# A change to a kernel

A Trainium2 kernel in Tile. Each change is traced through the code before it is run; then its result is given, and at the end why.

## The inputs

From the reference program:

~~~python
kernel_name = 'mk_perceiver_d1_seqx_r2_a373e8'
~~~

The reference program's inputs, by name, type and shape:

~~~text
x: float32 [8, 64, 512]
ctx_1024: float32 [8, 1601, 512]
mask_BxS2_if0: int32 [8, 1601]
L0_xattn_Wk: float32 [512, 512]
L0_xattn_bk: float32 [512]
L0_xattn_Wv: float32 [512, 512]
L0_xattn_bv: float32 [512]
L0_xattn_Wq: float32 [512, 512]
L0_xattn_bq: float32 [512]
L0_xattn_Woff: float32 [80, 512]
L0_xattn_boff: float32 [80]
L0_xattn_Wo: float32 [512, 512]
L0_xattn_bo: float32 [512]
L0_attn_log_A: float32 [512]
L0_attn_W_B: float32 [512, 512]
L0_attn_b_B: float32 [512]
L0_attn_W_C: float32 [512, 512]
L0_attn_b_C: float32 [512]
L0_attn_W_D: float32 [512, 512]
L0_attn_b_D: float32 [512]
L0_attn_log_dt: float32 [1]
L0_ffn_router_weight: float32 [16, 512]
L0_ffn_router_bias: float32 [16]
L0_ffn_w_gate: float32 [16, 256, 512]
L0_ffn_w_up: float32 [16, 256, 512]
L0_ffn_w_down: float32 [16, 512, 256]
~~~

## The kernel

This version passes the check below. Parts that the changes do not touch are left out, as marked.

~~~python
import math
from contextlib import ExitStack
import ml_dtypes
import numpy as np
import concourse.bass as bass
import concourse.bacc as bacc
import concourse.tile as tile
from concourse import mybir
from concourse.bass_utils import run_bass_kernel_spmd
from concourse.masks import make_identity
from concourse._compat import with_exitstack
F32 = mybir.dt.float32
F32R = mybir.dt.float32r
BF16 = mybir.dt.bfloat16
F16 = mybir.dt.float16
I32 = mybir.dt.int32
U32 = mybir.dt.uint32
AF = mybir.ActivationFunctionType
ALU = mybir.AluOpType
AX = mybir.AxisListType
PSUM = bass.MemoryType.PSUM
P = 128
B, Q, D = 8, 64, 512
T = B * Q
H, HD, NK = 16, 32, 5
S = 1601
NC = D // P
NT = T // P
HT = T // 2
E, I = 16, 256
LO_POS, HI_POS = 96, 1569
NQ = NK * Q
BLOCKS = [3, 3, 3, 2, 2, 2] + [1] * 4 + [0] * 6
ORDER = [0, 6, 1, 7, 2, 8, 3, 9, 4, 5]
UNITS = [r for r in ORDER for _ in range(BLOCKS[r])]
NU = len(UNITS)
FEW = [10, 11, 12, 13]
CAP = 32
FEWAT = [4, 7, 10, 13]
NM = NU + len(FEW)
NOVER = 15
MAGIC = 12582912.0
NBLK = 13
class Work:
    def __init__(self, nc):
        self.nc = nc
    def split(self, hi, lo, src, lo_eng=None, hi_eng=None):
        nc = self.nc
        if hi_eng is None:
            nc.scalar.copy(hi, src)
        else:
            hi_eng.tensor_copy(hi, src)
        return (lo_eng or nc.vector).tensor_tensor(lo, src, hi, ALU.subtract)
    def mm3(self, out, lh, rh, steps, more_follow=False):
        n = len(steps)
        for i, k in enumerate(steps):
            lhi, llo = lh(k)
            rhi, rlo = rh(k)
            last = i == n - 1 and not more_follow
            self.nc.tensor.matmul(out, lhi, rlo, start=(i == 0), stop=False)
            self.nc.tensor.matmul(out, lhi, rhi, start=False, stop=False)
            self.nc.tensor.matmul(out, llo, rhi, start=False, stop=last)
def layernorms(nc, pool, xs, outs, tag, centred=None):
    V = nc.vector
    n = len(xs)
    mv = pool.tile([P, n, 2], F32, name=f"bmv{tag}", tag=f"bmv{n}")
    for i, x in enumerate(xs):
        st = pool.tile([P, 6], F32, name=f"bst{tag}{i}", tag="bst")
# ... lines 69 to 74 left out
    ve = pool.tile([P, n], F32, name=f"ve{tag}", tag=f"ve{n}")
    V.tensor_scalar(ve, mv[:, :, 1], 1e-5, None, ALU.add)
    xh = pool.tile([P, n], F32, name=f"xh{tag}", tag=f"xh{n}")
    V.tensor_scalar(xh, ve, -0.5, None, ALU.mult)
    sh = pool.tile([P, n], I32, name=f"sh{tag}", tag=f"sh{n}")
    V.tensor_scalar(sh, ve.bitcast(I32), 1, None, ALU.arith_shift_right)
    y = pool.tile([P, n], F32, name=f"y{tag}", tag=f"y{n}")
    V.tensor_scalar(y.bitcast(I32), sh, -1.0, 1597463007.0, ALU.mult, ALU.add)
    t = pool.tile([P, n], F32, name=f"t{tag}", tag=f"t{n}")
    for _ in range(3):
        if n == 1:
            V.scalar_tensor_tensor(t, y, y, xh, ALU.mult, ALU.mult)
        else:
            V.tensor_tensor(t, y, y, ALU.mult)
            V.tensor_tensor(t, t, xh, ALU.mult)
        V.scalar_tensor_tensor(y, t, 1.5, y, ALU.add, ALU.mult)
    if not centred:
        for i, x in enumerate(xs):
            V.tensor_scalar(outs[i], x, mv[:, i, 0:1], y[:, i:i + 1], ALU.subtract, ALU.mult)
    return y
@with_exitstack
def tile_perceiver(ctx: ExitStack, tc: tile.TileContext, a, out, dbg=None):
    nc = tc.nc
    wk = Work(nc)
    dbg = dbg or {}
    V = nc.vector
    const = ctx.enter_context(tc.tile_pool(name="const", bufs=1))
    ident = const.tile([P, P], F32, name="ident")
    make_identity(nc, ident)
    x1 = const.tile([P, NT, D], F32, name="x1")
    xv = a["x"].rearrange("(t p) d -> p t d", p=P)
    cones = const.tile([P, 120], F32, name="cones")
    V.memset(cones, 1.0)
    farflag = const.tile([1, 1], I32, name="farflag")
    small = ctx.enter_context(tc.tile_pool(name="small", bufs=4))
    dram = ctx.enter_context(tc.tile_pool(name="dram", bufs=1, space=bass.MemoryType.DRAM))
    xn2d = dram.tile([T, D], F32, name="xn2d")
    ixd = dram.tile([NT, 80, P], F32, name="ixd")
    pools = {}
    def psum(stack, w, n):
        if w:
            pools["w"] = stack.enter_context(tc.tile_pool(name="psW", bufs=w, space=PSUM))
        pools["n"] = stack.enter_context(tc.tile_pool(name="psN", bufs=n, space=PSUM))
    def wide(nm):
        return pools["w"].tile([P, 1024], F32, name=nm, tag="w")
    def narrow(nm):
        return pools["n"].tile([P, 512], F32, name=nm, tag="n")
    def after(first, second):
        tc.add_manual_dep(second.ins, first.ins.name, mybir.DependencyInfo(
            mybir.DependencyClass.NoSync, mybir.DependencyReason.DATA), reason="order")
    def transposed(xn, hi, lo, tt, nm):
        ps = narrow(f"tr{nm}")
        for c in range(NC):
            nc.tensor.transpose(ps[:, c * P:(c + 1) * P], xn[:, c * P:(c + 1) * P], ident)
        v = ps.rearrange("p (c t) -> p c t", c=NC)
        wk.split(hi[:, :, tt * P:(tt + 1) * P], lo[:, :, tt * P:(tt + 1) * P], v)
    def route_constants():
        c = {}
        for nm, sh, dtp in (("rbR", [P, E], F32), ("c_iota", [P, P], F32), ("c_tri", [P, 2, P], BF16),
                            ("c_jlt", [P, 4, 4], F32), ("c_ndg", [P, 4, 4], F32), ("c_tok", [P, NT], F32),
                            ("c_idx", [P, P], F16), ("c_shift", [CAP, 4, P], BF16), ("c_few", [E, P], BF16),
                            ("c_rev", [1, E], BF16), ("c_c16", [P, P], BF16), ("c_rk", [E, 2, P], BF16),
                            ("c_ecol", [E, 1], BF16)):
            c[nm] = rt.tile(sh, dtp, name=nm)
            nc.sync.dma_start(c[nm], a[nm])
        return c
    rt = ctx.enter_context(tc.tile_pool(name="rt", bufs=1))
    pools["r"] = rt
    lg = rt.tile([P, NT, E], F32, name="lg")
    NK4 = NT * 4
    def r_(shape, nm, dtp=F32):
        return pools["r"].tile([P] + shape, dtp, name=nm, tag=nm)
    def route_half(h, rs):
        if h == 0:
            rs.update(sc=r_([NT, E], "scs"), ch=r_([NT, 4, 4], "ch"), oh=r_([NT, 4, E], "oh"),
                      msk=r_([NT, E], "msk", BF16), jblk=r_([NT, E], "jblk"), rank=r_([NT, E], "rank"),
                      posk=r_([NT, 4], "posk"), R=r_([NK4, P], "R", F16))
# ... lines 152 to 154 left out
        def f_(shape, nm, dtp=F32):
            return rt.tile([P] + shape, dtp, name=f"{nm}{h}", tag=f"{nm}{h}")
# ... lines 157 to 189 left out
        with nc.allow_low_precision(reason="sums of four numbers 0 or 1 with at most one 1"):
# ... lines 191 to 198 left out
    def route_places(h, rs):
# ... lines 200 to 205 left out
        tmp = rt.tile([P, 2, 4, E], F32, name=f"tmp{h}", tag=f"tmp{h}")
# ... lines 207 to 212 left out
    def route_order(rs):
        msk, iot, tri = (rs[k] for k in ("msk", "c_iota", "c_tri"))
        pk = wide("key")
# ... lines 216 to 222 left out
        key = rt.tile([E, E + 1], F32, name="key", tag="key")
        V.tensor_copy(key, pk[:E, :E + 1])
        GT = rt.tile([E, E], BF16, name="GT", tag="GT")
# ... lines 226 to 229 left out
        OT = rt.tile([E, E], BF16, name="OT", tag="OT")
        V.tensor_scalar(OT, po[:E, :E], rs["c_tok"][:E, 0:1], -1.0, ALU.subtract, ALU.is_equal)
        OF = rt.tile([E, E], BF16, name="OF", tag="OF")
        V.scalar_tensor_tensor(OF, key[:, :E], 16.0 * (CAP + 1), OT, ALU.is_lt, ALU.mult)
        rc = rt.tile([E, 1], F32, name="rc", tag="rc")
        V.tensor_copy(rc, po[:E, E:E + 1])
        Oc = rt.tile([E, E], BF16, name="Oc", tag="Oc")
# ... lines 237 to 242 left out
        eri = rt.tile([1, E], I32, name="eri", tag="eri")
# ... lines 244 to 247 left out
        rs.update(pb=pb, eri=eri, blk=blk)
    def chosen(rs, un, n, nm):
        tmp = r_([NT, 4, E], "tmp")
        unk = r_([NK4], "unk")
        V.tensor_tensor(tmp, rs["oh"], un[:, :, None, :].to_broadcast([P, NT, 4, E]), ALU.mult)
        V.tensor_reduce(unk, tmp.rearrange("p t k e -> p (t k) e"), axis=AX.X, op=ALU.add)
        UO = r_([NK4, n], f"UO{nm}", F16)
        sh = [P, NK4, n]
        V.tensor_tensor(UO, rs["c_idx"][:, None, 1:n + 1].to_broadcast(sh), unk[:, :, None].to_broadcast(sh),
                        ALU.is_equal)
        return UO
    def slot_tokens(rs, UO, n):
        pt = narrow("slots")
        for i in range(NK4):
            nc.tensor.matmul(pt[:, :n], rs["R"][:, i], UO[:, i], start=(i == 0), stop=(i == NK4 - 1))
        return pt
    def slot_weights(rs, UO, n, nm, before=None):
        sh = [P, NK4, n]
        VW = r_([NK4, 3, n], f"VW{nm}", BF16)
# ... lines 267 to 277 left out
    def summed(s3, sw):
        V.tensor_tensor(sw, s3[:, 0], s3[:, 1], ALU.add)
        V.tensor_tensor(sw, sw, s3[:, 2], ALU.add)
    def scatter_places(tok, sidx, emp):
        V.tensor_scalar(emp, tok, 0.5, 4096.0, ALU.is_lt, ALU.mult)
        return V.scalar_tensor_tensor(sidx, tok, -1.0, emp, ALU.add, ALU.add)
    def route_units(rs):
# ... lines 285 to 292 left out
        UO = chosen(rs, un, NM, "m")
# ... lines 294 to 298 left out
        rs.update(gidx=gidx, UO=UO, tok=tok, tb=tb, last=last)
    def route_weights(rs, before):
        oh, sc, UO, R, tok, gidx = (rs[k] for k in ("oh", "sc", "UO", "R", "tok", "gidx"))
        sidx, sw = rs["sidx"], rs["sw"]
        emp = r_([NU + 1], "emp")
        scatter_places(tok[:, :NU], sidx[:, :NU], emp[:, :NU])
        R1 = r_([NK4, P], "R1", BF16)
        V.tensor_scalar(R1, R, 1.0, None, ALU.min)
        tmp = r_([NT, 4, E], "tmpw")
        after(rs["last"], V.tensor_tensor(tmp, oh, sc[:, :, None, :].to_broadcast([P, NT, 4, E]), ALU.mult))
        wts = r_([NT, 4], "wts")
        wtf = wts.rearrange("p t k -> p (t k)")
        V.tensor_reduce(wtf, tmp.rearrange("p t k e -> p (t k) e"), axis=AX.X, op=ALU.add)
        wsum = r_([NT], "wsum")
        V.tensor_reduce(wsum, wts, axis=AX.X, op=ALU.add)
        V.tensor_scalar(wsum, wsum, 1e-20, None, ALU.add)
        V.reciprocal(wsum, wsum)
        V.tensor_tensor(wts, wts, wsum[:, :, None].to_broadcast([P, NT, 4]), ALU.mult)
        V.tensor_scalar(wts, wts, 2.5, None, ALU.mult)
        wp = r_([3, NK4], "wp", BF16)
        w1 = r_([NK4], "w1")
        V.tensor_copy(wp[:, 0], wtf)
        V.tensor_tensor(w1, wtf, wp[:, 0], ALU.subtract)
        V.tensor_copy(wp[:, 1], w1)
        V.tensor_tensor(wp[:, 2], w1, wp[:, 1], ALU.subtract)
        rs.update(wp=wp, R1=R1)
        s3 = slot_weights(rs, UO, NM, "m", before)
        summed(s3[:, :, :NU], sw[:, :NU])
        nf = len(FEW)
        few = rt.tile([CAP, 5, nf], BF16, name="few", tag="few")
        hund = rt.tile([CAP, nf], F32, name="hund", tag="hund")
        tf = tok[:CAP, NU:NM]
        V.tensor_scalar(hund, tf, 1.0 / 16.0, -0.46875, ALU.mult, ALU.add)
        V.tensor_scalar(hund, hund, MAGIC, -MAGIC, ALU.add, ALU.add)
        V.tensor_scalar(few[:, 0], hund, 16.0, None, ALU.mult)
        V.scalar_tensor_tensor(few[:, 1], hund, -16.0, tf, ALU.mult, ALU.add)
        V.tensor_copy(few[:, 2:], s3[:CAP, :, NU:NM])
        pf = narrow("few")
        for g in range(nf):
            nc.tensor.matmul(pf[:, :5], rs["c_shift"][:, g], few[:, :, g], start=(g == 0), stop=(g == nf - 1))
        f5 = r_([5], "f5")
        V.tensor_copy(f5, pf[:, :5])
        tfew = r_([1], "tfew")
        V.tensor_tensor(tfew, f5[:, 0:1], f5[:, 1:2], ALU.add)
        V.tensor_scalar(gidx[:, NU:], tfew, -1.0, 0.0, ALU.add, ALU.max)
        scatter_places(tfew, sidx[:, NU:], emp[:, NU:])
        summed(f5[:, 2:, None], sw[:, NU:])
        over = r_([E], "over")
        V.tensor_tensor(over, rs["blk"], rs["tb"][:, 0], ALU.subtract)
        V.tensor_scalar(over, over, 0.0, None, ALU.max)
        oend = r_([E], "oend")
        V.tensor_tensor_scan(oend, rs["c_tri"][:, 1, :E], over, 0.0, ALU.mult, ALU.add)
        nov = rt.tile([1, 1], I32, name="nov", tag="nov")
        V.tensor_copy(nov, oend[0:1, E - 1:E])
        rs.update(over=over, oend=oend, nov=nov)
    def route_beyond(rs):
# ... lines 355 to 363 left out
        UO = chosen(rs, un, NOVER, "o")
# ... lines 365 to 375 left out
        V.tensor_reduce(exf, ex1, axis=AX.X, op=ALU.add)
        exi = r_([NOVER], "exi", I32)
        V.tensor_scalar(exi, exf, 15.0, None, ALU.min)
        return gidx, sidx, sw, exi
    def layers(general, rs):
        xs = ExitStack()
        psum(xs, 3, 2)
        xp = xs.enter_context(tc.tile_pool(name="xp", bufs=1))
        w8 = xs.enter_context(tc.tile_pool(name="w8", bufs=1))
        rawp = xs.enter_context(tc.tile_pool(name="rawp", bufs=2))
        def load_split(nm, shape, pool, tag=None, lo_engs=(nc.gpsimd,)):
            raw = rawp.tile(shape, F32, name=f"{nm}r", tag="raw")
            hi = pool.tile(shape, F32R, name=f"{nm}h", tag=(tag or nm) + "h")
            lo = pool.tile(shape, F32R, name=f"{nm}l", tag=(tag or nm) + "l")
            n = shape[1] // len(lo_engs)
            for i, eng in enumerate(lo_engs):
                cs = slice(i * n, (i + 1) * n)
                nc.sync.dma_start(raw[:, cs], a[nm][:, cs])
            for i, eng in enumerate(lo_engs):
                cs = slice(i * n, (i + 1) * n)
                wk.split(hi[:, cs], lo[:, cs], raw[:, cs], lo_eng=eng)
            return hi, lo
        def load(nm, shape, pool, dtp=F32):
            t_ = pool.tile(shape, dtp, name=nm)
            nc.sync.dma_start(t_, a[nm])
            return t_
        ap_ = xs.enter_context(tc.tile_pool(name="ap", bufs=2 if general else 3))
        qT = xp.tile([P, NC, T], F32, name="qT")
        flags = xp.tile([80, 2], F32, name="flags")
        kv = {}
        al = ExitStack()
        kvp = al.enter_context(tc.tile_pool(name="kvp", bufs=2 if general else 4))
        crp = al.enter_context(tc.tile_pool(name="crp", bufs=2))
        def load_ctx(b, src=None):
            cr = crp.tile([P, NC, P], F32, name=f"cr{b}", tag="cr")
            nc.sync.dma_start(cr, a["ctxw"][b] if src is None else src)
            return cr
        def project_kv(b, src=None):
            cr = load_ctx(b, src)
            ch = crp.tile([P, NC, P], F32R, name=f"ch{b}", tag="ch")
            cl = crp.tile([P, NC, P], F32R, name=f"cl{b}", tag="cl")
            wk.split(ch, cl, cr, lo_eng=nc.gpsimd)
            kv[b] = kvp.tile([P, 2, D], F32, name=f"kv{b}", tag="kv")
            for j, (wh, wl) in enumerate((wkk, wvv)):
                ps = narrow(f"kvp{b}{j}")
                wk.mm3(ps, lambda c: (ch[:, c, :], cl[:, c, :]),
                       lambda c: (wh[:, c, :], wl[:, c, :]), range(NC))
                V.tensor_tensor(kv[b][:, j], ps, bkv[:, j], ALU.add)
        with ExitStack() as es:
            ep = es.enter_context(tc.tile_pool(name="ep", bufs=1))
            ip = es.enter_context(tc.tile_pool(name="ip", bufs=2))
# ... lines 427 to 440 left out
            Lf = ep.tile([80, B, Q], F32, name="Lf")
            Lif = ep.tile([80, B, Q], F32, name="Lif")
            def two_parts(nm):
                t_ = ap_.tile([P, 2, NC, HT], F32R, name=f"{nm}hl", tag="A")
                return t_[:, 0], t_[:, 1]
            def lengths():
                mf = ep.tile([P, 13, B], F32, name="mf")
                V.tensor_scalar(mf, mk, -1.0, 1.0, ALU.mult, ALU.add)
                ml = ep.tile([P, B], F32, name="ml")
# ... lines 450 to 452 left out
                L = ep.tile([80, B], F32, name="L")
                V.tensor_scalar(L, lps[:80, :B], -1.0, None, ALU.add)
                V.tensor_copy(Lf, L[:, :, None].to_broadcast([80, B, Q]))
                Li = ep.tile([80, B], F32, name="Li")
                V.reciprocal(Li, L)
                V.tensor_copy(Lif, Li[:, :, None].to_broadcast([80, B, Q]))
            for h in range(2):
                xnh, xnl = two_parts(f"xn{h}")
                xn = [ip.tile([P, D], F32, name=f"xn{2 * h + tt}", tag=f"xn{tt}", bufs=1) for tt in range(2)]
# ... lines 462 to 483 left out
                raw = ip.tile([80, HT], F32, name=f"ix{h}", tag="ix")
# ... lines 485 to 489 left out
                u = ip.tile([80, HT], F32, name=f"u{h}", tag="u")
# ... lines 491 to 495 left out
                V.scalar_tensor_tensor(u, u, 0.0, Lb, ALU.is_lt, ALU.mult)
                V.tensor_tensor(raw, raw, u, ALU.add)
                V.tensor_scalar(raw, raw, 1.0 / 800.0, -1.0, ALU.mult, ALU.add)
                V.tensor_scalar(raw, raw, 1.0, float(S), ALU.add, ALU.mult)
                V.tensor_scalar(raw, raw, -1.0, 0.5, ALU.add, ALU.mult)
                for tt in range(2):
                    nc.sync.dma_start(ixd[2 * h + tt], raw[:, tt * P:(tt + 1) * P])
                fl = ip.tile([80, HT], F32, name=f"fl{h}", tag="fl")
                V.tensor_scalar(fl, raw, float(LO_POS - 1), None, ALU.is_gt)
                V.scalar_tensor_tensor(fl, raw, float(HI_POS), fl, ALU.is_lt, ALU.mult)
                V.tensor_reduce(flags[:, h:h + 1], fl, axis=AX.X, op=ALU.max)
            if not general:
                for b in range(4):
                    project_kv(b)
        vp = al.enter_context(tc.tile_pool(name="vp", bufs=4))
        qp = al.enter_context(tc.tile_pool(name="qp", bufs=2))
        lp = al.enter_context(tc.tile_pool(name="lp", bufs=1))
        wself = rawp.tile([P, 8, P], F32, name="wself", tag="raw")
        nc.sync.dma_start(wself, a["c_wsel"])
        wsel = lp.tile([P, 8, P], F32R, name="wsel")
        nc.scalar.copy(wsel, wself)
        ssel = load("c_ssel", [P, 60], lp)
        borow = load("bo", [P, D], lp)
        wo = load_split("WoT", [P, NC, D], lp)
        def row_weights(t, q4, minus_pos):
            A = ap_.tile([P, 20, P], F32, name=f"A{t}{q4}", tag="A")
            Af = A.rearrange("p i t -> p (i t)")
            src = ixd[t, q4 * 20:(q4 + 1) * 20].rearrange("(o k) t -> o (k t)", o=1)
            nc.sync.dma_start(Af, src.to_broadcast([P, 20 * P]))
            nc.scalar.activation(Af, Af, AF.Abs, bias=minus_pos)
            V.tensor_scalar(Af, Af, -1.0, 0.0, ALU.add, ALU.min)
            return A
        def sample(t, q4, j, A):
            ps = wide(f"s{t}{q4}{j}").rearrange("p (b n) -> p b n", b=2)[:, :, :NQ]
            for bb in range(2):
                for hh in range(4):
                    col = (q4 * 4 + hh) * HD
                    nc.tensor.matmul(ps[hh * 32:(hh + 1) * 32, bb],
                                     kv[2 * t + bb][:, j, col:col + HD],
                                     A[:, hh * 5:(hh + 1) * 5, bb * Q:(bb + 1) * Q],
                                     start=True, stop=True, tile_position=(0, hh * 32))
            return ps
        def product(t, q4, pk):
            pr = qp.tile([P, 2, NQ], F32, name=f"pr{t}{q4}", tag="pr")
            qv = qT[:, q4, t * P:(t + 1) * P].rearrange("p (b q) -> p b q", b=2)
            V.tensor_tensor(pr.rearrange("p b (k q) -> p b k q", k=NK),
                            pk.rearrange("p b (k q) -> p b k q", k=NK),
                            qv[:, :, None, :].to_broadcast([P, 2, NK, Q]), ALU.mult)
            return pr
        def score(q4, prs, scp):
            for qq, pr in ((q4 - 1, prs[0]), (q4, prs[1])):
                for bb in range(2):
                    g = bb * 2 + qq % 2
                    nc.tensor.matmul(scp[g * 32:(g + 1) * 32, :NQ],
                                     ssel[:, 28 - 4 * (qq // 2):60 - 4 * (qq // 2)], pr[:, bb],
                                     start=(qq < 2), stop=(qq >= 2), tile_position=(0, g * 32))
        def softmax(t, scp):
            sv = scp[:, :NQ].rearrange("p (k q) -> p k q", k=NK)
            mn = small.tile([P, Q], F32, name=f"mn{t}", tag="mn")
            V.tensor_reduce(mn, sv.rearrange("p k q -> p q k"), axis=AX.X, op=ALU.min)
            ex = qp.tile([P, NK, Q], F32, name=f"ex{t}", tag="ex")
            V.tensor_tensor(ex, sv, mn[:, None, :].to_broadcast([P, NK, Q]), ALU.subtract)
            nc.scalar.activation(ex, ex, AF.Exp, scale=-0.5 / math.sqrt(HD))
            sm = small.tile([P, Q], F32, name=f"sm{t}", tag="sm")
            V.tensor_reduce(sm, ex.rearrange("p k q -> p q k"), axis=AX.X, op=ALU.add)
            rc = small.tile([P, Q], F32, name=f"rc{t}", tag="rc")
            V.reciprocal(rc, sm)
            V.tensor_scalar(rc, rc, -0.5, None, ALU.mult)
            V.tensor_tensor(ex, ex, rc[:, None, :].to_broadcast([P, NK, Q]), ALU.mult)
            ah = qp.tile([P, NQ], F32R, name=f"ah{t}", tag="ah", bufs=1)
            al_ = qp.tile([P, NQ], F32R, name=f"al{t}", tag="al", bufs=1)
            wk.split(ah, al_, ex.rearrange("p k q -> p (k q)"))
            return ah, al_
        def weigh(t, q4, at, svq, cT):
            pb = wide(f"pb{t}{q4}").rearrange("p (b n) -> p b n", b=2)[:, :, :NQ]
            for bb in range(2):
                w = wsel[:, bb * 4 + q4, :]
                nc.tensor.matmul(pb[:, bb], w, at[0], start=True, stop=False)
                nc.tensor.matmul(pb[:, bb], w, at[1], start=False, stop=True)
            pm = qp.tile([P, 2, NQ], F32, name=f"pm{t}{q4}", tag="pm")
            V.tensor_tensor(pm, pb, svq, ALU.mult)
            V.tensor_reduce(cT[:, q4].rearrange("p (b q) -> p b q", b=2),
                            pm.rearrange("p b (k q) -> p b q k", k=NK), axis=AX.X, op=ALU.add)
        def new_cT(t):
            return lp.tile([P, NC, P], F32, name=f"cT{t}", tag="cT")
        def output(t, cT):
            cTh = lp.tile([P, NC, P], F32R, name=f"cTh{t}", tag="cTh")
            cTl = lp.tile([P, NC, P], F32R, name=f"cTl{t}", tag="cTl")
            wk.split(cTh, cTl, cT)
            nc.gpsimd.tensor_tensor(x1[:, t, :], x1[:, t, :], borow, ALU.add)
            po = narrow(f"wo{t}")
            wk.mm3(po, lambda c: (cTh[:, c, :], cTl[:, c, :]),
                   lambda c: (wo[0][:, c, :], wo[1][:, c, :]), range(NC))
            V.tensor_tensor(x1[:, t, :], po, x1[:, t, :], ALU.add)
        ssw = {}
        def ss_weights(i):
            if i == 0:
                ssw["b"] = load_split("WBT", [P, NC, D], w8, "wa")
            elif i == 1:
                ssw["d"] = load_split("WDT", [P, NC, D], w8, "wb")
            else:
                raw = rawp.tile([P, NC, D], F32, name="WCTr", tag="raw")
                nc.sync.dma_start(raw, a["WCT"])
                hi = ap_.tile([P, NC, D], F32R, name="WCTh", tag="A")
                lo = ap_.tile([P, NC, D], F32R, name="WCTl", tag="A")
                wk.split(hi, lo, raw)
                ssw["c"] = hi, lo
        if not general:
            steps = [(t, q4) for t in range(NT) for q4 in range(4)]
            n = len(steps)
            A = {0: row_weights(0, 0, npos), 1: row_weights(0, 1, npos)}
            svs, prs, scps, att, cTs = {}, {}, {}, {}, {}
            for i in range(n + 5):
                if i + 2 < n:
                    A[i + 2] = row_weights(*steps[i + 2], npos)
                if i < n:
# ... lines 612 to 617 left out
                    svs[i] = vp.tile([P, 2, NQ], F32, name=f"svq{t}{q4}", tag="svq")
# ... lines 619 to 636 left out
        else:
            for t in range(NT):
                acc = lp.tile([P, 2, 4, 2, NQ], F32, name=f"acc{t}", tag="acc")
                V.memset(acc, 0.0)
                with tc.For_i(0, NBLK, 1) as i:
                    far = qp.tile([P, 1], F32, name=f"far{t}", tag="far")
# ... lines 643 to 646 left out
                    for q4 in range(4):
                        A = row_weights(t, q4, far)
# ... lines 649 to 662 left out
        if not general:
            fm = small.tile([80, 1], F32, name="flagm", tag="flagm")
# ... lines 665 to 670 left out
        sp = xs.enter_context(tc.tile_pool(name="sp", bufs=1))
        s2h = [xs.enter_context(tc.tile_pool(name=f"s2{h}", bufs=1)) for h in range(2)]
        s2t = xs.enter_context(tc.tile_pool(name="s2t", bufs=2))
# ... lines 674 to 677 left out
        dt = sp.tile([P, 1], F32, name="dt")
        nc.scalar.activation(dt, scol[:, 8:9], AF.Exp)
        abar = sp.tile([P, NC], F32, name="abar")
# ... lines 681 to 683 left out
        am = sp.tile([P, NC, HT], F32, name="am")
        nc.gpsimd.tensor_tensor(am, m0[:, None, :].to_broadcast([P, NC, HT]),
                                abar[:, :, None].to_broadcast([P, NC, HT]), ALU.mult)
        bsum = sp.tile([P, D], F32, name="bsum")
# ... lines 688 to 690 left out
        def ss_in(h):
            s2 = s2h[h]
            xh = s2.tile([P, NC, HT], F32R, name=f"sxh{h}", tag="sxh")
            xl = s2.tile([P, NC, HT], F32R, name=f"sxl{h}", tag="sxl")
            xn = [s2.tile([P, D], F32, name=f"sxn{2 * h + tt}", tag=f"sxn{tt}") for tt in range(2)]
            layernorms(nc, small, [x1[:, 2 * h + tt, :] for tt in range(2)], xn, f"s{h}")
            for tt in range(2):
                t = 2 * h + tt
                transposed(xn[tt], xh, xl, tt, f"s{t}")
                nc.gpsimd.tensor_tensor(x1[:, t, :], x1[:, t, :], bsum, ALU.add)
            st[h] = (xh, xl)
        def ss_state(h):
            s2 = s2h[h]
            xh, xl = st[h]
            bu = s2.tile([P, NC, HT], F32, name=f"bu{h}", tag="bu")
            xsc = s2.tile([P, NC, HT], F32, name=f"xsc{h}", tag="xsc")
            xsh = s2.tile([P, NC, HT], F32R, name=f"xsh{h}", tag="xsh")
            xsl = s2.tile([P, NC, HT], F32R, name=f"xsl{h}", tag="xsl")
# ... lines 709 to 721 left out
        def ss_out(t):
            xh, xl, xsh, xsl = st[t // 2]
            ts = slice((t % 2) * P, (t % 2 + 1) * P)
            ps = narrow(f"y{t}")
            parts = [(xh, xl, wd, k) for k in range(NC)] + [(xsh, xsl, wc, k) for k in range(NC)]
            wk.mm3(ps, lambda i: (i[0][:, i[3], ts], i[1][:, i[3], ts]),
                   lambda i: (i[2][0][:, i[3]], i[2][1][:, i[3]]), parts)
            V.tensor_tensor(x1[:, t, :], x1[:, t, :], ps, ALU.add)
        def ff_in(t):
            s2 = s2h[t // 2]
            nc.sync.dma_start(out[t * P:(t + 1) * P, :], x1[:, t, :])
            xc = s2.tile([P, D], F32, name=f"fxc{t}", tag=f"sxn{t % 2}")
            pl = narrow(f"lg{t}")
            def logits(i, xc):
                pt = narrow(f"ftr{t}")
                for c in range(NC):
                    nc.tensor.transpose(pt[:, c * P:(c + 1) * P], xc[:, c * P:(c + 1) * P], ident)
                fT = s2t.tile([P, NC, P], F32, name=f"fT{t}", tag="fT")
                nc.scalar.copy(fT.rearrange("p c t -> p (c t)"), pt)
                for c in range(NC):
                    nc.tensor.matmul(pl[:, :E], fT[:, c], wr[:, c], start=(c == 0), stop=(c == NC - 1))
            rstd = layernorms(nc, small, [x1[:, t, :]], [xc], f"f{t}", logits)
            V.tensor_scalar(lg[:, t], pl[:, :E], rstd, None, ALU.mult)
            xn = s2t.tile([P, D], F32, name=f"fxn{t}", tag="fxn")
# ... lines 746 to 761 left out
        route_half(1, rs)
        if "x2" in dbg and not general:
            nc.sync.dma_start(dbg["x2"].rearrange("(t p) d -> p t d", p=P), x1)
        route_order(rs)
        route_places(1, rs)
        route_units(rs)
        xs.close()
    def experts(general, rs):
        ms = ExitStack()
        psum(ms, 0, 8)
        g_ = "g" if general else ""
        pools["r"] = ms.enter_context(tc.tile_pool(name="rm", bufs=1))
        er2 = rt.tile([1, E], I32, name="er2", tag="er2")
        erf = [rt.tile([1, 1], I32, name=f"erf{g}", tag=f"erf{g}") for g in range(4)]
        rs.update(sidx=r_([NU + 1], "sidx", I32), sw=r_([NU + 1], "sw"))
        mr = ms.enter_context(tc.tile_pool(name="mr", bufs=2))
        mg = ms.enter_context(tc.tile_pool(name="mg", bufs=2))
        md = ms.enter_context(tc.tile_pool(name="md", bufs=2))
        mx = ms.enter_context(tc.tile_pool(name="mx", bufs=3))
        mq = ms.enter_context(tc.tile_pool(name="mq", bufs=1))
        NGU = NC * D
        NW = NGU + 2 * D
        first_idx = rs["eri"][0:1, 0:1]
        class Weights:
            def __init__(self, nm, idx):
                self.nm, self.idx = f"{nm}{g_}", idx
            def source(self):
                e = nc.values_load(self.idx, engines=[mybir.EngineType.SP], min_val=0, max_val=15,
                                   skip_runtime_bounds_check_because="an expert's number")
                return a["moe"][bass.ds(e, 1)].rearrange("o p w -> p (o w)")
            def load(self):
                src = self.source()
                self.raw = []
                for p_ in range(3):
                    r = mr.tile([P, 1024], F32, name=f"mr{self.nm}{p_}", tag=f"mr{p_}")
                    nc.sync.dma_start(r, src[:, p_ * 1024:(p_ + 1) * 1024])
                    self.raw.append(r)
            def split(self, part):
                nm = self.nm
                if part == 0:
                    self.gh = mg.tile([P, NGU], F32R, name=f"gh{nm}", tag="gh")
                    self.gl = mg.tile([P, NGU], F32R, name=f"gl{nm}", tag="gl")
                    self.dh = md.tile([P, 2 * D], F32R, name=f"dh{nm}", tag="dh")
                    self.dl = md.tile([P, 2 * D], F32R, name=f"dl{nm}", tag="dl")
                if part < 2:
                    cs = slice(part * 1024, (part + 1) * 1024)
                    h, l = self.gh[:, cs], self.gl[:, cs]
                else:
                    h, l = self.dh, self.dl
                s_ = wk.split(h, l, self.raw[part])
                if self.idx is first_idx:
                    after(rs["last"], s_)
                    if part == 0:
                        after(s_, V.tensor_copy(er2, rs["eri"]))
        class Whole(Weights):
            def load(self):
                src = self.source()
                self.raw = mq.tile([P, NW], F32, name=f"mq{self.nm}", tag=f"mq{self.nm}")
                for p_ in range(3):
                    cs = slice(p_ * 1024, (p_ + 1) * 1024)
                    nc.sync.dma_start(self.raw[:, cs], src[:, cs])
        class Unit:
            def __init__(self, nm, w, gidx, sidx, sw):
                self.nm, self.w, self.gidx, self.sidx, self.sw = f"{nm}{g_}", w, gidx, sidx, sw
            def gather(self):
                self.xg = mx.tile([P, D], F32, name=f"xg{self.nm}", tag="xg", bufs=5)
                nc.gpsimd.indirect_dma_start(
                    out=self.xg, out_offset=None, in_=xn2d,
                    in_offset=bass.IndirectOffsetOnAxis(ap=self.gidx, axis=0))
            def rows(self):
                self.xh = mx.tile([P, NC, P], F32R, name=f"mxh{self.nm}", tag="mxh")
                self.xl = mx.tile([P, NC, P], F32R, name=f"mxl{self.nm}", tag="mxl")
                transposed(self.xg, self.xh, self.xl, 0, f"m{self.nm}")
            def gate_up(self, half):
                w = self.w
                if half == 0:
                    self.pg = narrow(f"pg{self.nm}")
                for c in (2 * half, 2 * half + 1):
                    ws = slice(c * D, (c + 1) * D)
                    nc.tensor.matmul(self.pg, self.xh[:, c], w.gl[:, ws], start=(c == 0), stop=False)
                    nc.tensor.matmul(self.pg, self.xh[:, c], w.gh[:, ws], start=False, stop=False)
                    self.gu = nc.tensor.matmul(self.pg, self.xl[:, c], w.gh[:, ws], start=False,
                                               stop=(c == NC - 1))
            def act(self):
                self.hs = mx.tile([P, I], F32, name=f"hs{self.nm}", tag="hs")
                nc.scalar.activation(self.hs, self.pg[:, :I], AF.Silu)
                self.hu = V.tensor_tensor(self.hs, self.hs, self.pg[:, I:], ALU.mult)
            def turned(self):
                ph = narrow(f"ph{self.nm}")
                for c in range(2):
                    nc.tensor.transpose(ph[:, c * P:(c + 1) * P], self.hs[:, c * P:(c + 1) * P], ident)
                return ph[:, :I]
            def turn(self):
                self.hh = mx.tile([P, I], F32R, name=f"hh{self.nm}", tag="hh")
                self.hl = mx.tile([P, I], F32R, name=f"hl{self.nm}", tag="hl")
                wk.split(self.hh, self.hl, self.turned())
            def down(self):
                w = self.w
                self.py = narrow(f"py{self.nm}")
                wk.mm3(self.py, lambda c: (self.hh[:, c * P:(c + 1) * P], self.hl[:, c * P:(c + 1) * P]),
                       lambda c: (w.dh[:, c * D:(c + 1) * D], w.dl[:, c * D:(c + 1) * D]), range(2))
            def store(self):
                y = mx.tile([P, D], F32, name=f"y{self.nm}", tag="y", bufs=2)
                nc.scalar.activation(y, self.py, AF.Copy, scale=self.sw)
                nc.gpsimd.indirect_dma_start(
                    out=out, out_offset=bass.IndirectOffsetOnAxis(ap=self.sidx, axis=0),
                    in_=y, in_offset=None, compute_op=ALU.add, bounds_check=T - 1, oob_is_err=False)
        class Shared(Unit):
            def quads(self, ps, lhs, k0, kn):
                for k in kn:
                    for g in range(4):
                        gs = slice(g * CAP, (g + 1) * CAP)
                        nc.tensor.matmul(ps[gs, :], lhs[:, k - k0, gs], self.w[g].raw[:, k * D:(k + 1) * D],
                                         start=(k == k0), stop=(k == k0 + lhs.shape[1] - 1),
                                         tile_position=(0, g * CAP))
            def rows(self):
                ps = narrow(f"tr{self.nm}")
                for c in range(NC):
                    nc.tensor.transpose(ps[:, c * P:(c + 1) * P], self.xg[:, c * P:(c + 1) * P], ident)
                self.xT = mx.tile([P, NC, P], F32, name=f"mxT{self.nm}", tag="mxh")
                nc.scalar.copy(self.xT.rearrange("p c t -> p (c t)"), ps)
            def gate_up(self, half):
                if half == 0:
                    self.pg = narrow(f"pg{self.nm}")
                self.quads(self.pg, self.xT, 0, (2 * half, 2 * half + 1))
            def turn(self):
                self.hT = mx.tile([P, 2, P], F32, name=f"mhT{self.nm}", tag="hh")
                nc.scalar.copy(self.hT.rearrange("p c t -> p (c t)"), self.turned())
            def down(self):
                self.py = narrow(f"py{self.nm}")
                self.quads(self.py, self.hT, NC, (NC, NC + 1))
        def run_units(U, hooks={}):
            n = len(U)
            ws, first = [], {}
            for i, un in enumerate(U):
                if isinstance(un.w, Weights) and un.w not in ws:
                    first[i] = len(ws)
                    ws.append(un.w)
            def do(i, f, *args):
                if 0 <= i < n:
                    getattr(U[i], f)(*args)
            def wdo(i, f, *args):
                if i in first:
                    getattr(ws[first[i]], f)(*args)
            def wload(k):
                if k < len(ws):
                    ws[k].load()
            LEAD = 1
            wload(LEAD - 1)
            for i in range(-4, n + 3):
                do(i + 4, "gather")
                do(i - 1, "act")
                if i in hooks:
                    hooks[i](U[i - 1] if i > 0 else None)
                wdo(i + 2, "split", 0)
                if i + 2 in first:
                    wload(first[i + 2] + LEAD)
                do(i, "gate_up", 0)
                do(i - 1, "turn")
                do(i - 2, "store")
                wdo(i + 2, "split", 1)
                do(i, "gate_up", 1)
                do(i + 1, "rows")
                wdo(i + 2, "split", 2)
                do(i - 1, "down")
        gidx, sidx, sw = rs["gidx"], rs["sidx"], rs["sw"]
        rw = {r: Weights(f"r{r}", first_idx if r == 0 else er2[0:1, r:r + 1]) for r in ORDER}
        fw = [Whole(f"f{g}", erf[g][0:1, 0:1]) for g, r in enumerate(FEW)]
        def at(u):
            return gidx[:, u:u + 1], sidx[:, u:u + 1], sw[:, u:u + 1]
        units = [Unit(u, rw[r], *at(u)) for u, r in enumerate(UNITS)]
        units.insert(NU - 1, Shared("f", fw, *at(NU)))
        def load_few(g):
            def f(u):
                after(u.hu, V.tensor_copy(erf[g], rs["eri"][0:1, FEW[g]:FEW[g] + 1]))
                fw[g].load()
            return f
        hooks = {i: load_few(g) for g, i in enumerate(FEWAT)}
        hooks[1] = lambda u: route_weights(rs, u.gu)
        run_units(units, hooks)
        def over_units(by, x0, x1_):
            gi, si, sw_, exi = by
            run_units([Unit(f"x{x}", Weights(f"x{x}", exi[0:1, x:x + 1]), gi[:, x:x + 1], si[:, x:x + 1],
                            sw_[:, x:x + 1]) for x in range(x0, x1_)])
        if general:
            over_units(route_beyond(rs), 0, NOVER)
        else:
            nover = nc.values_load(rs["nov"][0:1, 0:1], min_val=0, max_val=NOVER,
                                   skip_runtime_bounds_check_because="only compared")
            with tc.If(nover > 0):
                by = route_beyond(rs)
                over_units(by, 0, 3)
                with tc.If(nover > 3):
                    over_units(by, 3, 6)
                    with tc.If(nover > 6):
                        over_units(by, 6, NOVER)
        ms.close()
        pools["r"] = rt
    state = {}
    layers(False, state)
    experts(False, state)
    nfar = nc.values_load(farflag[0:1, 0:1], min_val=0, max_val=1 << 20,
                          skip_runtime_bounds_check_because="only compared")
# ... lines 965 to 971 left out
    def lhs(m):
        n, k = m.shape
        return np.ascontiguousarray(m.T.reshape(k // P, P, n).transpose(1, 0, 2))
    def percol(v):
        return np.ascontiguousarray(v.reshape(-1, P).T)
# ... lines 977 to 1003 left out
    gu = np.concatenate([w["L0_ffn_w_gate"], w["L0_ffn_w_up"]], axis=1)
    gu = gu.transpose(0, 2, 1).reshape(E, NC, P, D).transpose(0, 2, 1, 3).reshape(E, P, NC * D)
# ... lines 1006 to 1043 left out
    ws = np.zeros((P, 8, P), f)
    for bb in range(2):
        for q4 in range(4):
# ... lines 1047 to 1053 left out
def kernel(**inputs):
    arrays = layout(**inputs)
    nc = bacc.Bacc("TRN2", target_bir_lowering=False, num_devices=1)
    aps = {n: nc.dram_tensor(n, v.shape, mybir.dt.from_np(v.dtype), kind="ExternalInput").ap()
           for n, v in arrays.items()}
    out = nc.dram_tensor("out", (T, D), F32, kind="ExternalOutput").ap()
    with tile.TileContext(nc, schedule_with_timeline_sim=True) as tc:
        tile_perceiver(tc, aps, out)
    r = run_bass_kernel_spmd(nc, [arrays], core_ids=[0])
    return np.asarray(r.results[0]["out"]).reshape(B, Q, D)
~~~

## The check

Each version is built for the chip and then run in the instruction-level simulator with its race detector on. The run must end, and the outputs must be finite and agree with the reference within bounds. A version can fail by a data race, a semaphore race, a deadlock, NaN or inf, wrong values, a read of memory that it has not written, or a refusal by the build. The simulator fills memory that was never written with NaN and refuses most reads of bytes that still belong to an earlier tile. Tile gives a tile its slot at its first write; tiles of one tag take their slots in the order in which the code first writes them, while other ready work may be reordered; a deadlock over slots is found when the kernel is built.

## Change 1, to the kernel above

~~~diff
--- before.py
+++ after.py
@@ -1,5 +1,5 @@
 import math
-from contextlib import ExitStack
+from contextlib import ExitStack, contextmanager
 import ml_dtypes
 import numpy as np
 import concourse.bass as bass
@@ -36,9 +36,11 @@
 NU = len(UNITS)
 FEW = [10, 11, 12, 13]
 CAP = 32
-FEWAT = [4, 7, 10, 13]
+FEWAT = [3, 6, 10, 13]
 NM = NU + len(FEW)
 NOVER = 15
+PLUS = ()
+KSUM = [(t, q) for t in range(4) for q in range(4)]
 MAGIC = 12582912.0
 NBLK = 13
 class Work:
@@ -101,7 +103,6 @@
     const = ctx.enter_context(tc.tile_pool(name="const", bufs=1))
     ident = const.tile([P, P], F32, name="ident")
     make_identity(nc, ident)
-    x1 = const.tile([P, NT, D], F32, name="x1")
     xv = a["x"].rearrange("(t p) d -> p t d", p=P)
     cones = const.tile([P, 120], F32, name="cones")
     V.memset(cones, 1.0)
@@ -122,6 +123,18 @@
     def after(first, second):
         tc.add_manual_dep(second.ins, first.ins.name, mybir.DependencyInfo(
             mybir.DependencyClass.NoSync, mybir.DependencyReason.DATA), reason="order")
+    @contextmanager
+    def in_order(*engines):
+        bb = nc.cur_bb.bb
+        n = len(bb.instructions)
+        yield
+        prev = {}
+        for i in bb.instructions[n:]:
+            if i.engine in engines:
+                if i.engine in prev:
+                    tc.add_manual_dep(i, prev[i.engine], mybir.DependencyInfo(
+                        mybir.DependencyClass.NoSync, mybir.DependencyReason.DATA), reason="order")
+                prev[i.engine] = i.name
     def transposed(xn, hi, lo, tt, nm):
         ps = narrow(f"tr{nm}")
         for c in range(NC):
@@ -400,6 +413,7 @@
             nc.sync.dma_start(t_, a[nm])
             return t_
         ap_ = xs.enter_context(tc.tile_pool(name="ap", bufs=2 if general else 3))
+        x1 = xp.tile([P, NT, D], F32, name="x1")
         qT = xp.tile([P, NC, T], F32, name="qT")
         flags = xp.tile([80, 2], F32, name="flags")
         kv = {}
@@ -517,13 +531,18 @@
         ssel = load("c_ssel", [P, 60], lp)
         borow = load("bo", [P, D], lp)
         wo = load_split("WoT", [P, NC, D], lp)
+        def plus(t):
+            return not general and t in PLUS
         def row_weights(t, q4, minus_pos):
             A = ap_.tile([P, 20, P], F32, name=f"A{t}{q4}", tag="A")
             Af = A.rearrange("p i t -> p (i t)")
             src = ixd[t, q4 * 20:(q4 + 1) * 20].rearrange("(o k) t -> o (k t)", o=1)
             nc.sync.dma_start(Af, src.to_broadcast([P, 20 * P]))
             nc.scalar.activation(Af, Af, AF.Abs, bias=minus_pos)
-            V.tensor_scalar(Af, Af, -1.0, 0.0, ALU.add, ALU.min)
+            if plus(t):
+                nc.scalar.activation(Af, Af, AF.Relu, bias=1.0, scale=-1.0)
+            else:
+                V.tensor_scalar(Af, Af, -1.0, 0.0, ALU.add, ALU.min)
             return A
         def sample(t, q4, j, A):
             ps = wide(f"s{t}{q4}{j}").rearrange("p (b n) -> p b n", b=2)[:, :, :NQ]
@@ -550,17 +569,19 @@
                                      ssel[:, 28 - 4 * (qq // 2):60 - 4 * (qq // 2)], pr[:, bb],
                                      start=(qq < 2), stop=(qq >= 2), tile_position=(0, g * 32))
         def softmax(t, scp):
+            sign = 0.5 if plus(t) else -0.5
             sv = scp[:, :NQ].rearrange("p (k q) -> p k q", k=NK)
             mn = small.tile([P, Q], F32, name=f"mn{t}", tag="mn")
-            V.tensor_reduce(mn, sv.rearrange("p k q -> p q k"), axis=AX.X, op=ALU.min)
+            V.tensor_reduce(mn, sv.rearrange("p k q -> p q k"), axis=AX.X,
+                            op=ALU.max if plus(t) else ALU.min)
             ex = qp.tile([P, NK, Q], F32, name=f"ex{t}", tag="ex")
             V.tensor_tensor(ex, sv, mn[:, None, :].to_broadcast([P, NK, Q]), ALU.subtract)
-            nc.scalar.activation(ex, ex, AF.Exp, scale=-0.5 / math.sqrt(HD))
+            nc.scalar.activation(ex, ex, AF.Exp, scale=sign / math.sqrt(HD))
             sm = small.tile([P, Q], F32, name=f"sm{t}", tag="sm")
             V.tensor_reduce(sm, ex.rearrange("p k q -> p q k"), axis=AX.X, op=ALU.add)
             rc = small.tile([P, Q], F32, name=f"rc{t}", tag="rc")
             V.reciprocal(rc, sm)
-            V.tensor_scalar(rc, rc, -0.5, None, ALU.mult)
+            V.tensor_scalar(rc, rc, sign, None, ALU.mult)
             V.tensor_tensor(ex, ex, rc[:, None, :].to_broadcast([P, NK, Q]), ALU.mult)
             ah = qp.tile([P, NQ], F32R, name=f"ah{t}", tag="ah", bufs=1)
             al_ = qp.tile([P, NQ], F32R, name=f"al{t}", tag="al", bufs=1)
@@ -574,8 +595,14 @@
                 nc.tensor.matmul(pb[:, bb], w, at[1], start=False, stop=True)
             pm = qp.tile([P, 2, NQ], F32, name=f"pm{t}{q4}", tag="pm")
             V.tensor_tensor(pm, pb, svq, ALU.mult)
-            V.tensor_reduce(cT[:, q4].rearrange("p (b q) -> p b q", b=2),
-                            pm.rearrange("p b (k q) -> p b q k", k=NK), axis=AX.X, op=ALU.add)
+            cv = cT[:, q4].rearrange("p (b q) -> p b q", b=2)
+            if not general and (t, q4) in KSUM:
+                pk = pm.rearrange("p b (k q) -> p b k q", k=NK)
+                nc.gpsimd.tensor_tensor(pk[:, :, 0:2], pk[:, :, 0:2], pk[:, :, 2:4], ALU.add)
+                nc.gpsimd.tensor_tensor(cv, pk[:, :, 0], pk[:, :, 1], ALU.add)
+                nc.gpsimd.tensor_tensor(cv, cv, pk[:, :, 4], ALU.add)
+            else:
+                V.tensor_reduce(cv, pm.rearrange("p b (k q) -> p b q k", k=NK), axis=AX.X, op=ALU.add)
         def new_cT(t):
             return lp.tile([P, NC, P], F32, name=f"cT{t}", tag="cT")
         def output(t, cT):
@@ -776,15 +803,13 @@
         rs.update(sidx=r_([NU + 1], "sidx", I32), sw=r_([NU + 1], "sw"))
         mr = ms.enter_context(tc.tile_pool(name="mr", bufs=2))
         mg = ms.enter_context(tc.tile_pool(name="mg", bufs=2))
-        md = ms.enter_context(tc.tile_pool(name="md", bufs=2))
         mx = ms.enter_context(tc.tile_pool(name="mx", bufs=3))
         mq = ms.enter_context(tc.tile_pool(name="mq", bufs=1))
-        NGU = NC * D
-        NW = NGU + 2 * D
+        NW = (NC + 2) * D
         first_idx = rs["eri"][0:1, 0:1]
         class Weights:
             def __init__(self, nm, idx):
-                self.nm, self.idx = f"{nm}{g_}", idx
+                self.nm, self.idx, self.adds = f"{nm}{g_}", idx, []
             def source(self):
                 e = nc.values_load(self.idx, engines=[mybir.EngineType.SP], min_val=0, max_val=15,
                                    skip_runtime_bounds_check_because="an expert's number")
@@ -797,22 +822,18 @@
                     nc.sync.dma_start(r, src[:, p_ * 1024:(p_ + 1) * 1024])
                     self.raw.append(r)
             def split(self, part):
-                nm = self.nm
                 if part == 0:
-                    self.gh = mg.tile([P, NGU], F32R, name=f"gh{nm}", tag="gh")
-                    self.gl = mg.tile([P, NGU], F32R, name=f"gl{nm}", tag="gl")
-                    self.dh = md.tile([P, 2 * D], F32R, name=f"dh{nm}", tag="dh")
-                    self.dl = md.tile([P, 2 * D], F32R, name=f"dl{nm}", tag="dl")
-                if part < 2:
-                    cs = slice(part * 1024, (part + 1) * 1024)
-                    h, l = self.gh[:, cs], self.gl[:, cs]
-                else:
-                    h, l = self.dh, self.dl
-                s_ = wk.split(h, l, self.raw[part])
+                    self.hi, self.lo = ([mg.tile([P, 1024], F32R, name=f"m{x}{self.nm}{p_}", tag=f"m{x}{p_}")
+                                         for p_ in range(3)] for x in "hl")
+                for cs in (slice(0, D), slice(D, 2 * D)):
+                    s_ = wk.split(self.hi[part][:, cs], self.lo[part][:, cs], self.raw[part][:, cs])
                 if self.idx is first_idx:
                     after(rs["last"], s_)
                     if part == 0:
                         after(s_, V.tensor_copy(er2, rs["eri"]))
+            def part(self, k):
+                cs = slice(k % 2 * D, (k % 2 + 1) * D)
+                return self.hi[k // 2][:, cs], self.lo[k // 2][:, cs]
         class Whole(Weights):
             def load(self):
                 src = self.source()
@@ -837,11 +858,10 @@
                 if half == 0:
                     self.pg = narrow(f"pg{self.nm}")
                 for c in (2 * half, 2 * half + 1):
-                    ws = slice(c * D, (c + 1) * D)
-                    nc.tensor.matmul(self.pg, self.xh[:, c], w.gl[:, ws], start=(c == 0), stop=False)
-                    nc.tensor.matmul(self.pg, self.xh[:, c], w.gh[:, ws], start=False, stop=False)
-                    self.gu = nc.tensor.matmul(self.pg, self.xl[:, c], w.gh[:, ws], start=False,
-                                               stop=(c == NC - 1))
+                    gh, gl = w.part(c)
+                    nc.tensor.matmul(self.pg, self.xh[:, c], gl, start=(c == 0), stop=False)
+                    nc.tensor.matmul(self.pg, self.xh[:, c], gh, start=False, stop=False)
+                    self.gu = nc.tensor.matmul(self.pg, self.xl[:, c], gh, start=False, stop=(c == NC - 1))
             def act(self):
                 self.hs = mx.tile([P, I], F32, name=f"hs{self.nm}", tag="hs")
                 nc.scalar.activation(self.hs, self.pg[:, :I], AF.Silu)
@@ -859,13 +879,17 @@
                 w = self.w
                 self.py = narrow(f"py{self.nm}")
                 wk.mm3(self.py, lambda c: (self.hh[:, c * P:(c + 1) * P], self.hl[:, c * P:(c + 1) * P]),
-                       lambda c: (w.dh[:, c * D:(c + 1) * D], w.dl[:, c * D:(c + 1) * D]), range(2))
+                       lambda c: w.part(NC + c), range(2))
             def store(self):
-                y = mx.tile([P, D], F32, name=f"y{self.nm}", tag="y", bufs=2)
+                y = mx.tile([P, D], F32, name=f"y{self.nm}", tag="y")
                 nc.scalar.activation(y, self.py, AF.Copy, scale=self.sw)
-                nc.gpsimd.indirect_dma_start(
+                add = nc.gpsimd.indirect_dma_start(
                     out=out, out_offset=bass.IndirectOffsetOnAxis(ap=self.sidx, axis=0),
                     in_=y, in_offset=None, compute_op=ALU.add, bounds_check=T - 1, oob_is_err=False)
+                adds = self.w.adds if isinstance(self.w, Weights) else []
+                for other in adds:
+                    tc.declare_no_dep(add.ins, other, reason="different rows")
+                adds.append(add.ins)
         class Shared(Unit):
             def quads(self, ps, lhs, k0, kn):
                 for k in kn:
@@ -908,22 +932,21 @@
                     ws[k].load()
             LEAD = 1
             wload(LEAD - 1)
-            for i in range(-4, n + 3):
-                do(i + 4, "gather")
+            for i in range(-5, n + 3):
+                do(i + 5, "gather")
                 do(i - 1, "act")
                 if i in hooks:
                     hooks[i](U[i - 1] if i > 0 else None)
-                wdo(i + 2, "split", 0)
+                do(i, "gate_up", 0)
+                do(i - 1, "turn")
+                do(i, "gate_up", 1)
+                do(i + 2, "rows")
+                do(i - 1, "down")
+                do(i - 2, "store")
+                for p_ in range(3):
+                    wdo(i + 2, "split", p_)
                 if i + 2 in first:
                     wload(first[i + 2] + LEAD)
-                do(i, "gate_up", 0)
-                do(i - 1, "turn")
-                do(i - 2, "store")
-                wdo(i + 2, "split", 1)
-                do(i, "gate_up", 1)
-                do(i + 1, "rows")
-                wdo(i + 2, "split", 2)
-                do(i - 1, "down")
         gidx, sidx, sw = rs["gidx"], rs["sidx"], rs["sw"]
         rw = {r: Weights(f"r{r}", first_idx if r == 0 else er2[0:1, r:r + 1]) for r in ORDER}
         fw = [Whole(f"f{g}", erf[g][0:1, 0:1]) for g, r in enumerate(FEW)]
@@ -937,8 +960,9 @@
                 fw[g].load()
             return f
         hooks = {i: load_few(g) for g, i in enumerate(FEWAT)}
-        hooks[1] = lambda u: route_weights(rs, u.gu)
-        run_units(units, hooks)
+        hooks[2] = lambda u: route_weights(rs, u.gu)
+        with in_order(mybir.EngineType.PE):
+            run_units(units, hooks)
         def over_units(by, x0, x1_):
             gi, si, sw_, exi = by
             run_units([Unit(f"x{x}", Weights(f"x{x}", exi[0:1, x:x + 1]), gi[:, x:x + 1], si[:, x:x + 1],
~~~

### Trace

1. Hunks in diff order.
 - Import of `contextmanager`; `FEWAT` 4,7 → 3,6; new `PLUS = ()` and `KSUM` with all 16 (t, q4) pairs.
 - `x1` (8 KiB a partition) moves from `const` to `xp`, inside `layers`.
 - New `in_order`, a NoSync chain over one engine's instructions.
 - `plus(t)` in `row_weights` and `softmax`: Relu or min, max or min, sign.
 - `weigh`: GpSimd adds replace the Vector reduce into `cT`.
 - `md`, `gh`, `gl`, `dh`, `dl` go; `mg` gets tags `mh0..2`, `ml0..2`; `part(k)` is added.
 - `y` goes from `bufs=2` to the pool's 3; `declare_no_dep` joins the adds of one weight set.
 - `run_units` is reordered, the gather lead becomes 5, `hooks[2]` replaces `hooks[1]`, and PE runs under `in_order`.

2. `PLUS` and `plus`. `t in PLUS` is false for every t, so the old `V.tensor_scalar(Af, Af, -1.0, 0.0, ALU.add, ALU.min)` stays, `sign` is -0.5 and the reduce op is `ALU.min`. Both places compute the old values; the Relu branch is never emitted.

3. `x1` in `xp`. Does anything outside `layers` read it? The printed readers `output`, `ss_in`, `ss_out`, `ff_in` and the dbg store are nested in `layers`, and the new line precedes them all. `experts` reads `xn2d`, `out` and `lg`-derived tiles only. The loading of `x1` is in left-out lines, so its first writer is not visible. The bytes move between two pools that coexist in `layers`, so that phase does not grow; `experts` gains 8 KiB and spends 2 KiB on the third `y`. The store `nc.sync.dma_start(out[...], x1[:, t, :])` is an accessor, so Tile's release covers reuse after `xs.close()`.

4. `weigh`. `pk` is `[P, 2, 5, 64]`. First add: `pk[:, :, 0:2] += pk[:, :, 2:4]`, leaving k0+k2 and k1+k3. Second: `cv` = their sum. Third: `cv + pk[:, :, 4]`. All five terms appear once. Are the operands legal on GpSimd? `pm` is from `qp` and `cT` from `lp`, both SBUF; the PSUM operand `pb` stays with `V.tensor_tensor(pm, pb, svq, ALU.mult)`. In the first and third adds output and first input coincide exactly, with no shifted overlap. The chained adds on Pool work on the same partitions, hence the same Q7 core's share, and Tile tracks the RAW edges anyway. The fp32 summing order differs only by rounding.

5. Weight tiles. Old bytes per set: 8+8+4+4 = 24 KiB; new: six tiles of 4 KiB = 24 KiB, times two buffers in both cases. `part(0)` gives columns 0:512 of tile 0, `part(3)` 512:1024 of tile 1, `part(4)` and `part(5)` the halves of tile 2. That matches the raw layout, where c·D of the gate/up region spans raw 0 and 1 and the down region is raw 2. `split` runs both halves of each, so every byte is written before use. `NW` = 6·512 = 3072 as before, and `Shared.quads` still reads `raw`.

6. `run_units` at the start. i=-5: gather 0. i=-2: gather 3, `rows(0)`, split of r0 (parts 0, 1, 2), then `wload(1)` for r6. `er2` is copied in part 0, so the `values_load` of r6 comes after its writer. i=0: `gate_up(0)` reads r0, split at -2. Is `xg` deep enough? At i, gather i+5 takes the slot of xg(i), last read by `rows(i)` at i-2. `mxh` with three buffers: `rows(i+2)` takes the slot of i-1, whose `gate_up` is past.

7. Routing values. i=2: `hooks[2]` has U[1], whose `gu` was set at i=1. It writes `sidx` and `sw` before `do(i - 2, "store")` first fires with unit 0, later in the same trip. The Shared unit sits at list index 18 and is gathered at i=13, long after `gidx[:, NU:]` is written. Hooks 3, 6, 10 and 13 use `u.hu` of U[i-1], set by `act(i-1)` earlier in the trip. The four `Whole` loads finish before `gate_up(18)`. No key collides with 2. `slot_weights` is partly left out, but its `before` instruction is earlier on PE.

8. Deadlock under the PE chain. The third set, r1 (units 4-6), is split at i=2 and takes r0's slots. r0's part 2 is still needed by `down(2)` at i=3, later in the code. Can PE be blocked ahead of `down(2)`? Between them PE has `gate_up(3)` with r6, `turn(2)` and `rows(5)`; none reads r1. `down(2)` needs `hh` from the Scalar and Vector split, which has no edge to r1's split. So r1 part 2 waits, `down(2)` completes, and `gate_up(4)` follows.
 In general set k goes into k-2's slots at trip i, and k-1 holds at least unit i+1, so k-2 ends at unit i, with `down(i)` at i+1 and `gate_up(i+2)` after. Last trips: unit 18 is Shared, unit 19 is r5 again, with r5's set made for unit 17; nothing later evicts it.

9. PSUM. The eight narrow slots hold per trip pg(i), ph(i-1), tr(i+2), py(i-1). pg is freed by `act` one trip later and py(i-1) by `store(i-1)` one trip later. Even with the hook's tiles, every release depends only on older PE work. `y(i-2)` has three slots. The chain follows code order, so its edges cannot contradict data edges. `bb.instructions` holding the traced instructions is builder behaviour not printed; it is used with the same argument order as `after`.

10. `over_units`. Three units with three sets: set 2 is split at i=0 into set 0's slots, freed by `down(0)` at i=1. PE is unchained there, and `gate_up(1)`, `turn(0)` and `down(0)` need no set 2. Each set has one unit, so `adds` is empty and no dependency is dropped.

11. `declare_no_dep`. The Trainium skill's DMA page warns that an accumulating DMA beside another access of the same bytes loses updates, and that two DMAs on one queue are unordered. Do two adds of one set share a row? Units 0, 1, 2 are slot blocks of expert r0. A token's four choices fill separate `oh` planes; if distinct, as top-k choices are (selection left out), the token has one slot in that expert. Empty slots get `sidx` = tok - 1 + 4096, above `bounds_check=T - 1`, and are dropped. Hence rows are disjoint.
 Across experts the dependency is not declared away: unit 3 (r6) has a fresh `adds`. Does unit 3 still wait for 0 and 1, not only 2? That needs the access history to keep all three; the code does not show it. It is the open risk, since r6 may share tokens with unit 0. The write of `out` from `x1` is waited for by unit 0 before issue.

12. Weighing. Values, spans, slots and PE order all close. The riskiest new access is the overlapping `indirect_dma_start` adds into `out`, closed by `sidx` naming each token once per expert, with `adds` kept per `Weights`. A data race there is the main alternative, followed by a builder objection to `in_order`. The forecast is a pass.

Verdict before the run: it passes the check (chance of passing: 71 in 100).

### Result

The version passed the check.

## Why change 1 passed

A near version deadlocked:

~~~text
DeadlockException: Deadlock detected!
Tile dhr1_2471 (needed by I-2520, InstTensorCopy from kernel.py::50) is waiting for a slot of tag 'dh' of pool 'md' (bufs=2); all of that tag's slots are held by dhr0_2269, dhr6_2335.
Tile xg10_2700 (needed by I-2703, InstDMACopy from kernel.py::841) is waiting for a slot of tag 'xg' of pool 'mx' (bufs=5); all of that tag's slots are held by xg5_2326, xg6_2388, xg7_2529, xg8_2577, xg9_2633.
If the tiles on a line above must be live at the same time, raise bufs= for their tag or give some of them another tag.
  line 1074, in kernel: with tile.TileContext(nc, schedule_with_timeline_sim=True) as tc:
~~~

From that version to this one (the hunks that bear on the fault; 10 others are left out):

~~~diff
--- before.py
+++ after.py
@@ -810,21 +823,16 @@
                     self.raw.append(r)
             def split(self, part):
-                nm = self.nm
                 if part == 0:
-                    self.gh = mg.tile([P, NGU], F32R, name=f"gh{nm}", tag="gh")
-                    self.gl = mg.tile([P, NGU], F32R, name=f"gl{nm}", tag="gl")
-                    self.dh = md.tile([P, 2 * D], F32R, name=f"dh{nm}", tag="dh")
-                    self.dl = md.tile([P, 2 * D], F32R, name=f"dl{nm}", tag="dl")
-                if part < 2:
-                    cs = slice(part * 1024, (part + 1) * 1024)
-                    h, l = self.gh[:, cs], self.gl[:, cs]
-                else:
-                    h, l = self.dh, self.dl
-                first_ = self.idx is first_idx
-                s_ = wk.split(h, l, self.raw[part], lo_eng=nc.gpsimd if part == 2 and not first_ else V)
+                    self.hi, self.lo = ([mg.tile([P, 1024], F32R, name=f"m{x}{self.nm}{p_}", tag=f"m{x}{p_}")
+                                         for p_ in range(3)] for x in "hl")
+                for cs in (slice(0, D), slice(D, 2 * D)):
+                    s_ = wk.split(self.hi[part][:, cs], self.lo[part][:, cs], self.raw[part][:, cs])
                 if self.idx is first_idx:
                     after(rs["last"], s_)
                     if part == 0:
                         after(s_, V.tensor_copy(er2, rs["eri"]))
+            def part(self, k):
+                cs = slice(k % 2 * D, (k % 2 + 1) * D)
+                return self.hi[k // 2][:, cs], self.lo[k // 2][:, cs]
         class Whole(Weights):
             def load(self):
@@ -922,20 +933,19 @@
             LEAD = 1
             wload(LEAD - 1)
-            for i in range(-4, n + 3):
-                do(i + 4, "gather")
+            for i in range(-5, n + 3):
+                do(i + 5, "gather")
                 do(i - 1, "act")
                 if i in hooks:
                     hooks[i](U[i - 1] if i > 0 else None)
-                wdo(i + 2, "split", 0)
+                do(i, "gate_up", 0)
+                do(i - 1, "turn")
+                do(i, "gate_up", 1)
+                do(i + 2, "rows")
+                do(i - 1, "down")
+                do(i - 2, "store")
+                for p_ in range(3):
+                    wdo(i + 2, "split", p_)
                 if i + 2 in first:
                     wload(first[i + 2] + LEAD)
-                do(i, "gate_up", 0)
-                do(i + 1, "rows")
-                do(i - 1, "turn")
-                do(i - 2, "store")
-                wdo(i + 2, "split", 1)
-                do(i, "gate_up", 1)
-                wdo(i + 2, "split", 2)
-                do(i - 1, "down")
         gidx, sidx, sw = rs["gidx"], rs["sidx"], rs["sw"]
         rw = {r: Weights(f"r{r}", first_idx if r == 0 else er2[0:1, r:r + 1]) for r in ORDER}
@@ -952,5 +962,5 @@
         hooks = {i: load_few(g) for g, i in enumerate(FEWAT)}
         hooks[2] = lambda u: route_weights(rs, u.gu)
-        with in_order(mybir.EngineType.PE, mybir.EngineType.Activation):
+        with in_order(mybir.EngineType.PE):
             run_units(units, hooks)
         def over_units(by, x0, x1_):
~~~

The easiest place to break is the third weight set's split. In trip 2 the code writes r1's tiles into r0's slots, but `down(2)`, in trip 3, still reads r0's part 2. `down(2)` needs `hh`, and `turn` makes it with `wk.split`, whose high half is `nc.scalar.copy(hi, src)`. If ScalarE had to follow code order, r1's part 2 copy would wait for r0's slot. `act(2)` and `turn(2)` would stand behind that copy, and `down(2)` would never release the slot.

The near version had `in_order(mybir.EngineType.PE, mybir.EngineType.Activation)`. Its message fits: `dhr1_2471` waits for a `dh` slot while `dhr0_2269` and `dhr6_2335` hold both. I-2520 is likely r1's high-half copy, though its engine is not printed. The `xg10_2700` wait is likely downstream, because `rows(5)` never frees `xg5_2326`.

Here `with in_order(mybir.EngineType.PE):` leaves ScalarE free to run `act(2)` and `turn(2)` first. On PE, `gate_up(3)`, `turn(2)`, `rows(5)` and `down(2)` need nothing of r1. Putting the splits last in a trip does not by itself cut the cycle: r1's split still precedes trip 3 in code. That mix was not run. The rule comes from the code plus the stated slot rule; the message confirms it.

On a chip. No chip run of this version is shown, and a pass in the simulator leaves that open.

The trace in hindsight. Step 8 decided it: "`down(2)` needs `hh` from the Scalar and Vector split, which has no edge to r1's split", and that is the edge the near version added.

Step 10 is false in "Three units with three sets": the printed calls take 3, 3 and 9 units, and 15 when general. Its argument still carries over, since each set there has one unit and those calls stand outside `in_order`.

Step 12 ranked the adds into `out` as the riskiest access and named the chain only as a possible builder objection, not as a way to deadlock over slots. Two smaller slips change no conclusion: step 3's "only" leaves out `ident` and `a["moe"]`, which `experts` also reads, and in step 8 set k-2 ends at unit i or earlier, since k-1 may hold several units. The result shows, for the simulator only, no fault from the doubts over `bb.instructions` in step 9 and over unit 3 waiting for earlier adds in step 11; a pass alone does not show that the chain was built. Step 3 (who loads `x1`) and step 11 (distinct choices) rested on left-out lines.

To carry over. When a change forces one engine into code order, check every slot-waiting write on that engine, or whose result that engine needs: unless another slot of the tag can come free, the old tile's last access must not be, or need, an instruction of the same chain behind the one that is held up.
